# A change to a kernel

A Trainium2 kernel in raw Bass. Each change is traced through the code before it is run; then its result is given, and at the end why.

## The inputs

The reference program's inputs, by name, type and shape:

~~~text
x: float32 [32, 128, 256]
ctx_1024: float32 [32, 128, 256]
g_xattn: float32 [1]
g_ffn: float32 [1]
L0_ffn_routing_W: float32 [8, 256]
L0_ffn_expert_bias: float32 [8]
L0_ffn_sW1: float32 [256, 128]
L0_ffn_sb1: float32 [128]
L0_ffn_sW2: float32 [128, 256]
L0_ffn_sb2: float32 [256]
L0_ffn_rW1: float32 [8, 256, 128]
L0_ffn_rb1: float32 [8, 128]
L0_ffn_rW2: float32 [8, 128, 256]
L0_ffn_rb2: float32 [8, 256]
~~~

## The kernel

This version passes the check below. Parts that the changes do not touch are left out, as marked.

~~~python
from contextlib import ExitStack
import concourse.bass as bass
from concourse import mybir
ALU = mybir.AluOpType
ACT = mybir.ActivationFunctionType
AX = mybir.AxisListType
F32 = mybir.dt.float32
F16 = mybir.dt.float16
BF16 = mybir.dt.bfloat16
I32 = mybir.dt.int32
P = 128
BIG = 1e30
LN_EPS = 1e-5
QB = 4
LAG = 2
RING = 4
SEG = 16
ROWS = 4
CH = 4
def build_kernel(nc, x, ctx_in, g_xattn, g_ffn, routing_W, expert_bias, sW1, sb1, sW2, sb2,
                 rW1, rb1, rW2, rb2, out):
    B, S, DM = x.shape
    E, H = rW1.shape[0], rW1.shape[2]
    NE = E + 1
    NB = 6 * E + 3
    KT = DM // P
    NCH = B // CH
    W = S // QB
    LANES = P // (QB * QB)
    T = S + LAG * (QB - 1)
    TOK = CH * S
# ... lines 32 to 34 left out
    with ctx:
        def sb(name, shape, dt=F32):
            return ctx.enter_context(nc.sbuf_tensor(name, shape, dt))
        def sem(name):
            return ctx.enter_context(nc.semaphore(name))
# ... lines 40 to 55 stand in the diff
        ident = sb("ident", [P, P])
        identb = sb("identb", [P, P], BF16)
        identh = sb("identh", [P, P], F16)
        ones = sb("ones", [P, P])
# ... lines 60 to 62 left out
        sel3 = sb("sel3", [3 * E, E, P], BF16)
        arenaT = sb("arenaT", [P, S * S // 2])
        arenaD = sb("arenaD", [P, (W + 1) * T])
        arenaA = sb("arenaA", [P, T * W])
        arenaI = sb("arenaI", [P, T * W])
        arenaF = sb("arenaF", [P, (T + 1) * W + T * W // 2])
# ... lines 69 to 75 left out
        w1s = arenaT[:, KT * NE * H:2 * KT * NE * H]
# ... lines 77 to 93 left out
        x2T = arenaA[:, 0:2 * KT * TOK].bitcast(F16).rearrange("p (r k n) -> p r k n", r=2, k=2 * KT)
        xn2h = arenaA[:, 2 * KT * TOK:2 * KT * TOK + CH * DM // 2].bitcast(F16).rearrange("p (k d) -> p k d", k=CH)
        xn2l = arenaA[:, 2 * KT * TOK + CH * DM // 2:2 * KT * TOK + CH * DM].bitcast(F16).rearrange("p (k d) -> p k d", k=CH)
        xn2 = arenaD[:, 0:CH * DM].rearrange("p (k d) -> p k d", k=CH)
# ... lines 98 to 104 stand in the diff
        st = sb("st", [P, CH, 6])
        mv = sb("mv", [P, 2, CH, 2])
# ... lines 107 to 109 left out
        pidx = sb("pidx", [P, 1], I32)
# ... lines 111 to 122 left out
        neghalf = sb("neghalf", [P, CH])
        half = sb("half", [P, CH * E])
        rstd2 = sb("rstd2", [P, 2, CH])
        lg = sb("lg", [P, CH, E])
        mag = sb("mag", [P, CH, E])
# ... lines 128 to 135 stand in the diff
        oh2 = sb("oh2", [P, CH, E])
        a2 = sb("a2", [P, CH, E])
        gate = sb("gate", [P, CH, E])
# ... lines 139 to 141 left out
        cf = sb("cf", [P, CH, NB], BF16)
        cfb = cf[:, :, 0:6 * E].rearrange("p k (b e) -> p k b e", e=E)
        bias = sb("bias", [NB, DM], BF16)
        bank = [ctx.enter_context(nc.psum_tensor(f"bank{i}", [P, 512], F32)) for i in range(8)]
# ... lines 146 to 148 left out
        w_in, passed = sem("w_in"), sem("passed")
        spilled = [sem(f"spilled{i}") for i in range(NCH)]
        lane_c = sem("lane_c")
        prep_T, prep_c = sem("prep_T"), sem("prep_c")
        dstep = sem("dstep")
        stats, bbs, xn_r, xnT_ps, xnT_r = (sem(n) for n in ("stats", "bbs", "xn_r", "xnT_ps", "xnT_r"))
# ... lines 155 to 161 stand in the diff
        bulk, turned, cand_r, dV_r, tab_ps, tab_r, spread_r = (sem(n) for n in (
            "bulk", "turned", "cand_r", "dV_r", "tab_ps", "tab_r", "spread_r"))
        b_part, b_in = sem("b_part"), sem("b_in")
        zero_r, above_r, relu_r, part_r = (sem(n) for n in ("zero_r", "above_r", "relu_r", "part_r"))
        walk = sem("walk")
        vT, vTc, low_r = sem("vT"), sem("vTc"), sem("low_r")
        mask_r, al, x1_r, st2, mv2, ve, rs2, xn2_r, x2_ps, x2_r = (sem(n) for n in (
            "mask_r", "al", "x1_r", "st2", "mv2", "ve", "rs2", "xn2_r", "x2_ps", "x2_r"))
        lg_ps, lg_r, spa, spb, pw, rt, cfT_ps, cfT_r = (sem(n) for n in (
            "lg_ps", "lg_r", "spa", "spb", "pw", "rt", "cfT_ps", "cfT_r"))
        h_ps, h_r, cb_ps, hs_r, y_e, y_r, o_r, o_out = (sem(n) for n in (
# ... lines 173 to 178 left out
        N_W = 12
        pXT = [bank[k][:, 0:DM] for k in range(2)]
# ... lines 181 to 187 stand in the diff
        NSEG = S // SEG
# ... lines 189 to 195 stand in the diff
        pH = [bank[2][:, :], bank[3][:, :]]
        pCb = [bank[4][:, :], bank[7][:, :]]
        pY = [bank[5 + k // 2][:, DM * (k % 2):DM * (k % 2) + DM] for k in range(CH)]
        def col(tile, c, k):
            return tile[:, bass.ds(CH * c + k, 1)] if not isinstance(c, int) else tile[:, CH * c + k:CH * c + k + 1]
        def row(tile, c, k):
            if isinstance(c, int):
                return tile[:, CH * c + k, :]
            return tile[:, bass.ds(CH * c + k, 1), :].rearrange("p a n -> p (a n)")
        def hbuf(par, s):
            return (par + s) % 2
# ... lines 207 to 217 stand in the diff
                for r in range(2):
                    first(2 * n + r + 1, 1 - r)
                    second(2 * n + r, r)
            first(NCH - 1, 1)
# ... lines 222 to 259 left out
        def _(pool):
# ... lines 261 to 300 left out
            pool.wait_ge(dall, 16 * QB * QB)
            pool.dma_start(w1f[:, :, E, :], sW1.rearrange("(k p) h -> p k h", p=P)).then_inc(w_in, 16)
# ... lines 303 to 310 stand in the diff
            pool.dma_start(b2[E:NE, :], sb2.rearrange("(a h) -> a h", a=1)).then_inc(w_in, 16)
            pool.dma_start(rw[:, :], routing_W).then_inc(w_in, 16)
            pool.dma_start(ebias[:, :],
# ... lines 314 to 329 stand in the diff
                                        ALU.subtract).then_inc(b_part, 1)
            for n in range(NSEG):
# ... lines 332 to 358 left out
            for c in range(NCH):
# ... lines 360 to 363 left out
                nc.gpsimd.tensor_scalar(var2[:, 0, :], mv[:, 0, :, 1], LN_EPS, None, ALU.add).then_inc(ve, 1)
                pool.wait_ge(ve, NCH + c + 1)
                nc.gpsimd.tensor_tensor(rstd2[:, 0, :], var2[:, 0, :], neghalf[:, :], ALU.pow).then_inc(rs2, 1)
# ... lines 367 to 374 stand in the diff
            for c in range(NCH):
                act.dma_start(ct[:, CH * c:CH * c + CH, :], c_v[:, CH * c:CH * c + CH, :]).then_inc(c_in[c], 16)
            nc.scalar.preload_act_table_set("sqrt_and_others")
            def evacuate(c, par):
# ... lines 379 to 390 left out
            nc.scalar.preload_act_table_set("silu_and_others")
            act.wait_ge(w_in, 16 * 13)
# ... lines 393 to 410 stand in the diff
                    for k in range(CH):
                        act.wait_ge(x2_ps, CH * c + k + 1)
                        nc.scalar.copy(x2T[:, par, :, S * k:S * k + S],
                                       pX[k % 2].rearrange("p (k n) -> p k n", n=S)).then_inc(x2_r, 1)
                def softplus():
                    nc.scalar.preload_act_table_set("natural_log_exp_and_others")
                    act.wait_ge(lg_r, 2 * c + 2)
                    nc.scalar.activation(ex[:, :, :], mag[:, :, :], ACT.Exp, scale=-1.0).then_inc(spa, 1)
# ... lines 419 to 442 stand in the diff
                nc.scalar.copy(b2part[:, part, :], b2rest if part else b2[:, :]).then_inc(b_part, 1)
            for q in range(QB):
                nc.scalar.copy(spreadM[:, q, :].rearrange("p (g a b) -> p g a b", g=QB, a=QB),
                               ident[:, :].rearrange("p (g a b) -> p g a b", g=QB, a=QB)[:, :, q:q + 1, :]
                               .to_broadcast([P, QB, QB, LANES])).then_inc(spread_r, 1)
            for n in range(NSEG):
                here = slice(W * SEG * n, W * SEG * (n + 1))
                act.wait_ge(flag, SEG * (n + 1) + 1)
                nc.scalar.mul(cand[:, here], DL[:, here], -0.75).then_inc(turned, 1)
                if n >= 2:
# ... lines 453 to 459 stand in the diff
                i = S - ROWS * (n + 1)
                if n in (4, 8, 12):
                    lo, hi = PARTS[n // 4 - 1]
                    act.wait_ge(above_r, n // 4)
                    nc.scalar.activation(V2[:, lo:hi, 1:W + 1], candv[:, lo:hi, :], ACT.Relu).then_inc(relu_r, 1)
                act.wait_ge(tab_ps, n + 1)
# ... lines 466 to 473 stand in the diff
            def turn_chunk(c):
                pe.wait_ge(c_in[c], 16)
# ... lines 476 to 483 left out
            def square_distances(c):
                for k in range(CH):
# ... lines 486 to 492 left out
                    mm = nc.tensor.matmul(pAB[k], ones[:, :], sqs[:, c % 2, k, :], start=False, stop=True)
                    mm.then_inc(ab_r, 1)
            turn_chunk(0)
            for c in range(NCH):
                if c + 1 < NCH:
                    turn_chunk(c + 1)
                square_distances(c)
            pe.wait_ge(w_in, 16 * 13)
# ... lines 501 to 508 stand in the diff
                pe.wait_ge(dV_r, 2)
                if i < CUT:
# ... lines 511 to 513 left out
                for q in range(QB):
                    first = W * (i + LAG * q)
                    mm = nc.tensor.matmul(pTab[n % 4][:, q, :], spreadM[:, q, :], dV[:, first:first + ROWS * W],
# ... lines 517 to 521 left out
            def products(o, lhsT, rhs):
                for i in range(KT):
                    nc.tensor.matmul(o, lhsT(0, i), rhs(0, i), start=(i == 0), stop=False)
                    nc.tensor.matmul(o, lhsT(0, i), rhs(1, i), start=False, stop=False)
                    mm = nc.tensor.matmul(o, lhsT(1, i), rhs(0, i), start=False, stop=(i == KT - 1))
                return mm
# ... lines 528 to 537 stand in the diff
                        pe.wait_ge(x2_r, CH * c + k + 1)
                        for i, part in enumerate((xn2h, xn2l)):
                            for n in range(KT):
                                o = S * (KT * i + n)
                                mm = nc.tensor.transpose(pX[k % 2][:, o:o + S], part[:, k, P * n:P * n + P], identh[:, :])
                        mm.then_inc(x2_ps, 1)
                def logits():
                    pe.wait_ge(x2_r, CH * c + CH + 2)
                    for k in range(CH):
# ... lines 547 to 608 stand in the diff
            dve.wait_ge(consts, 4)
            nc.vector.tensor_scalar(qidx[:, :], pidx[:, :], 32 - LANES, None, ALU.bitwise_and).then_inc(dstep, 1)
            dve.wait_ge(dstep, 1)
            nc.vector.tensor_copy(qf[:, :], qidx[:, :]).then_inc(dstep, 1)
# ... lines 613 to 616 left out
            nc.vector.memset(R[:, :, :], BIG).then_inc(dstep, 1)
            nc.vector.memset(M[:, :, :], BIG).then_inc(dstep, 1)
            nc.vector.memset(left[:, :, :], 0.0).then_inc(dstep, 1)
            nc.vector.tensor_copy(identb[:, :], ident[:, :]).then_inc(dstep, 1)
# ... lines 621 to 627 stand in the diff
            nc.vector.tensor_copy(R[:, RING - 1, 0:1], edgeR[:, :]).then_inc(dstep, 1)
            nc.vector.memset(VH[:, S:S + 1], S - 1.0).then_inc(dstep, 1)
            def measure(c, par):
                dve.wait_ge(x_in[par], 8 * (c - par) + 16)
# ... lines 632 to 670 left out
            guard(NCH - 4)
            normalise(NCH - 1, 1)
            for c in range(NCH - 3, NCH):
                guard(c)
# ... lines 675 to 681 stand in the diff
                two = slice(2 * (m % 2), 2 * (m % 2) + 2)
                nc.vector.tensor_tensor(DL[:, W * (2 * m + 1):W * (2 * m + 3)].rearrange("p (t w) -> p t w", w=W),
                                        R[:, two, 0:W], R[:, two, 1:W + 1], ALU.is_le).then_inc(flag, 1)
            def left_flags(m):
                two = slice(2 * (m % 2), 2 * (m % 2) + 2)
                nc.vector.tensor_tensor(LF[:, W * (2 * m + 1):W * (2 * m + 3)].rearrange("p (t w) -> p t w", w=W),
                                        R[:, two, 0:W], M[:, two, 1:W + 1], ALU.is_lt).then_inc(flag, 1)
            for t in range(T):
# ... lines 690 to 696 left out
                nc.vector.tensor_tensor_scan(R[:, cur, :], M[:, cur, :], Dall[:, :, t], BIG, ALU.min,
                                             ALU.add).then_inc(costs, 1)
                if t % 2 and t >= 3:
                    dve.wait_ge(flag, t)
                nc.vector.stream_shuffle(M[:, last, 0:1], R[:, prev, W:W + 1], shift[1]).then_inc(mins, 1)
# ... lines 702 to 707 stand in the diff
            dve.wait_ge(bulk, 1)
            nc.vector.scalar_tensor_tensor(out=cand[:, W * TAIL:], in0=LF[:, W * (TAIL + 1):W * (T + 1)], scalar=-1000.0,
                                           in1=cand[:, W * TAIL:], op0=ALU.mult, op1=ALU.add).then_inc(bulk, 1)
# ... lines 711 to 726 left out
            nc.vector.tensor_tensor(dVv[:, CUT:T, :], V2[:, CUT:T, 1:W + 1], V2[:, CUT:T, 0:W],
                                    ALU.subtract).then_inc(dV_r, 1)
            dve.sem_inc(walk, 1)
            READY = {1: 1, ROWS + 1: 2, 2 * ROWS + 1: 4, 4 * ROWS + 1: 8, 8 * ROWS + 1: 16, 16 * ROWS + 1: 24,
# ... lines 731 to 737 stand in the diff
                dve.wait_ge(walk, S - i)
                nc.vector.scalar_tensor_tensor(out=junk[:, :], in0=iotaL[:, :], scalar=VH[:, i + 1:i + 2], in1=table[:, i, :],
                                               op0=ALU.is_le, op1=ALU.mult, accum_out=VH[:, i:i + 1]).then_inc(walk, 1)
            dve.wait_ge(walk, S)
            dve.sem_inc(walk, 1)
            dve.wait_ge(vT, 1)
# ... lines 744 to 750 stand in the diff
                    nc.vector.scalar_tensor_tensor(out=mask[:, k, :], in0=iotaS[:, :], scalar=col(hiC, c, k),
                                                   in1=row(lowm, c, k), op0=ALU.is_le,
                                                   op1=ALU.subtract).then_inc(mask_r, 1)
            def front(c, par):
                done = [0]
                def link(ins):
                    ins.then_inc(chain, 1)
                    done[0] += 1
                    dve.wait_ge(chain, LINKS * c + done[0])
# ... lines 760 to 766 stand in the diff
                    for k in (k0, k0 + 1):
                        nc.vector.bn_stats(st[:, k, :], row(xt, c, k)).then_inc(st2, 1)
                def moments():
                    dve.wait_ge(st2, CH * c + CH)
                    hold()
                    for k in range(CH):
                        nc.vector.bn_aggr(mv[:, 0, k, :], st[:, k, :]).then_inc(mv2, 1)
                def norm():
                    dve.wait_ge(mv2, CH * c + CH)
                    dve.wait_ge(rs2, NCH + c + 1)
# ... lines 777 to 785 stand in the diff
                                                   in1=ebias[:, :].unsqueeze(1).to_broadcast([P, CH, E]),
                                                   op0=ALU.mult, op1=ALU.add).then_inc(lg_r, 1)
                    dve.wait_ge(lg_r, 2 * c + 1)
                    nc.vector.scalar_tensor_tensor(out=mag[:, :, :], in0=lg[:, :, :], scalar=-1.0, in1=lg[:, :, :],
                                                   op0=ALU.mult, op1=ALU.max).then_inc(lg_r, 1)
                def soft():
                    dve.wait_ge(spa, 2 * c + 1)
                    link(nc.vector.tensor_scalar(usum[:, :, :], ex[:, :, :], 1.0, None, ALU.add))
                    link(nc.vector.scalar_tensor_tensor(out=uerr[:, :, :], in0=usum[:, :, :], scalar=1.0,
                                                        in1=ex[:, :, :], op0=ALU.subtract, op1=ALU.subtract))
                    dve.wait_ge(spa, 2 * c + 2)
# ... lines 797 to 820 stand in the diff
                    dve.wait_ge(rt, 4 * c + 2)
                    link(nc.vector.tensor_tensor(res[:, :, :], gate[:, :, :], cfb[:, :, 2, :], ALU.subtract))
                    nc.vector.tensor_copy(cfb[:, :, 1:6:4, :],
                                          res[:, :, :].unsqueeze(2).to_broadcast([P, CH, 2, E])).then_inc(rt, 1)
                    dve.wait_ge(rt, 4 * c + 3)
                    link(nc.vector.tensor_tensor(res[:, :, :], res[:, :, :], cfb[:, :, 1, :], ALU.subtract))
                    nc.vector.tensor_copy(cfb[:, :, 0, :], res[:, :, :]).then_inc(rt, 1)
                    assert done[0] == LINKS
# ... lines 829 to 856 stand in the diff
    import numpy as _np
# ... lines 858 to 870 left out
~~~

## The check

Each version is built for the chip and then run in the instruction-level simulator with its race detector on. The run must end, and the outputs must be finite and agree with the reference within bounds. A version can fail by a data race, a semaphore race, a deadlock, NaN or inf, wrong values, a read of memory that it has not written, or a refusal by the build. The simulator fills memory that was never written with NaN and refuses most reads of bytes that still belong to an earlier tile. The race detector takes semaphore waits and drains, with what follows from them, as order. Queue order serves between TensorE's matmuls and transposes, except in the row-tile case below; on another engine it does not order a compute instruction's write after an earlier compute instruction's read, whatever the distance. It also counts as data races, when nothing orders them, two engines on one PSUM bank and 32-partition quadrant, reads included; two matmuls from different row tiles of one tiling mode into one bank and quadrant; and two Pool instructions in which different Q7 cores both read or both write the same 16 partitions, the cores being counted from each operand's start partition. A wait on an engine's compute instruction covers its earlier compute instructions. Most reads of SBUF or PSUM bytes last written under another tensor's name are refused, padding included.

## Change 1, to the kernel above

~~~diff
--- before.py
+++ after.py
@@ -40,16 +40,25 @@
         xt = sb("xt", [P, B, DM])
         ct = sb("ct", [P, B, DM])
         w1 = sb("w1", [P, 2, KT, NE, H], F16)
-        w2 = sb("w2", [P, NE, DM])
+        w2 = sb("w2", [P, 2, NE, DM], F16)
         b1row = sb("b1row", [NE, H])
         b1 = sb("b1", [P, NE])
         b2 = sb("b2", [NE, DM])
         rw = sb("rw", [E, DM])
         rwT = sb("rwT", [P, 2, KT, E], F16)
         rwF = sb("rwF", [P, KT, E])
-        wsum = sb("wsum", [P, 2])
-        wscale = sb("wscale", [P, 2])
-        wback = sb("wback", [P, 2])
+        wsum = sb("wsum", [P, 5])
+        norm = sb("norm", [P, 5])
+        wscale = sb("wscale", [P, 4])
+        wback = sb("wback", [P, 4])
+        bound = sb("bound", [P, 2])
+        hscale = sb("hscale", [P, 1])
+        bscale = sb("bscale", [P, 1])
+        isE = sb("isE", [P, 1])
+        notE = sb("notE", [P, 1])
+        pf = sb("pf", [P, 1])
+        outg = sb("outg", [P, 1])
+        wjunk = sb("wjunk", [P, NE])
         ebias = sb("ebias", [P, E])
         gates = sb("gates", [P, 2])
         gtanh = sb("gtanh", [P, 2])
@@ -98,7 +107,10 @@
         hid = arenaD[:, CH * DM:CH * DM + 2 * TOK].rearrange("p (r n) -> p r n", r=2)
         hsc = arenaD[:, CH * DM + 2 * TOK:CH * DM + 4 * TOK].rearrange("p (r n) -> p r n", r=2)
         ot = arenaF[:, 0:CH * DM].rearrange("p (k d) -> p k d", k=CH)
-        hsh = arenaD[:, CH * DM + 4 * TOK:CH * DM + 5 * TOK]
+        HO = CH * DM + TOK
+        halves = arenaF[:, HO:HO + 3 * TOK].bitcast(F16).rearrange("p (r a n) -> p r a n", r=3, a=2)
+        w2f = arenaA[:, T * W - NE * DM:]
+        w2fv = w2f.rearrange("p (e d) -> p e d", e=NE)
         mask = arenaD[:, CH * DM + 5 * TOK:CH * DM + 6 * TOK].rearrange("p (k s) -> p k s", k=CH)
         cfT = arenaF[0:NB, CH * DM:CH * DM + TOK].bitcast(BF16).rearrange("p (r n) -> p r n", r=2)
         dVv = dV.rearrange("p (t w) -> p t w", w=W)
@@ -128,8 +140,8 @@
         ex = sb("ex", [P, CH, E])
         ln = sb("ln", [P, CH, E])
         sp = sb("sp", [P, CH, E])
-        root = sb("root", [P, CH, E])
-        m1 = sb("m1", [P, CH])
+        root = sb("root", [P, 2, CH])
+        m1 = sb("m1", [P, 2, CH])
         eq = sb("eq", [P, CH, E])
         i1 = sb("i1", [P, CH])
         oh = sb("oh", [P, CH, E])
@@ -155,7 +167,9 @@
         cT_ps, cT_r, sq_r, ab_r, d2_r, dst_r, dall = (sem(n) for n in (
             "cT_ps", "cT_r", "sq_r", "ab_r", "d2_r", "dst_r", "dall"))
         dall_init = sem("dall_init")
-        ysh, chain = sem("ysh"), sem("chain")
+        chain = sem("chain")
+        chosen = sem("chosen")
+        norms, hi2_r, hl_r, own_r = sem("norms"), sem("hi2_r"), sem("hl_r"), sem("own_r")
         w_split, wsum_r, wscale_r, rwF_r = sem("w_split"), sem("wsum_r"), sem("wscale_r"), sem("rwF_r")
         hi_r, lo_r, sqh_r = sem("hi_r"), sem("lo_r"), sem("sqh_r")
         flag, mins, costs = sem("flag"), sem("mins"), sem("costs")
@@ -181,7 +195,7 @@
         pCT = [bank[2 + k][:, 0:DM] for k in range(2)]
         pAB = [bank[CH + k][:, 0:S] for k in range(CH)]
         pPrep = bank[3]
-        pSum = bank[2][:, 0:2]
+        pSum = bank[2][:, 0:4]
         pTab = [bank[4 + k][:, :].rearrange("p (q w) -> p q w", q=QB) for k in range(4)]
         BEFORE = 9
         NTAB = S // ROWS
@@ -189,7 +203,7 @@
         TAIL = NSEG * SEG
         CUT = 3 * S // 4
         PARTS = [(CUT - 32 * (n + 1), CUT - 32 * n) for n in range(3)]
-        pE = [bank[0][:, 0:DM], bank[1][:, 0:DM]]
+        pE = [bank[k // 2][:, DM * (k % 2):DM * (k % 2) + DM] for k in range(CH)]
         pLg = bank[0][:, DM:DM + CH * E].rearrange("p (k e) -> p k e", e=E)
         pX = [bank[k][:, 0:DM].bitcast(F16) for k in range(2)]
         pC = bank[1][0:NB, 0:TOK // 2].bitcast(BF16)
@@ -207,11 +221,15 @@
         def schedule(eng, front, ffn):
             for part in front(0, 0):
                 part()
-            with eng.Fori(0, NCH // 2 - 1) as n:
-                ffn(2 * n, 0, front(2 * n + 1, 1))
+            ffn(0, 0, front(1, 1))
+            with eng.Fori(0, NCH // 2 - 2) as n:
                 ffn(2 * n + 1, 1, front(2 * n + 2, 0))
+                ffn(2 * n + 2, 0, front(2 * n + 3, 1))
+            ffn(NCH - 3, 1, front(NCH - 2, 0))
             ffn(NCH - 2, 0, front(NCH - 1, 1))
             ffn(NCH - 1, 1, [])
+        def first_chunk(c):
+            return isinstance(c, int) and c == 0
         def pipeline(eng, first, second):
             first(0, 0)
             with eng.Fori(0, NCH // 2 - 1) as n:
@@ -303,8 +321,8 @@
             for k in range(KT):
                 pool.dma_start(w1f[:, k, 0:E, :],
                                rW1[:, P * k:P * k + P, :].rearrange("e p h -> p e h")).then_inc(w_in, 16)
-            pool.dma_start(w2[:, E, :], sW2).then_inc(w_in, 16)
-            pool.dma_start(w2[:, 0:E, :], rW2.rearrange("e h d -> h e d")).then_inc(w_in, 16)
+            pool.dma_start(w2fv[:, E, :], sW2).then_inc(w_in, 16)
+            pool.dma_start(w2fv[:, 0:E, :], rW2.rearrange("e h d -> h e d")).then_inc(w_in, 16)
             pool.dma_start(b1row[0:E, :], rb1).then_inc(w_in, 16)
             pool.dma_start(b1row[E:NE, :], sb1.rearrange("(a h) -> a h", a=1)).then_inc(w_in, 16)
             pool.dma_start(b2[0:E, :], rb2).then_inc(w_in, 16)
@@ -314,16 +332,34 @@
                            expert_bias.rearrange("(a e) -> a e", a=1).to_broadcast([P, E])).then_inc(w_in, 16)
             pool.dma_start(gates[:, 0:1], g_xattn.rearrange("(a e) -> a e", a=1).to_broadcast([P, 1])).then_inc(w_in, 16)
             pool.dma_start(gates[:, 1:2], g_ffn.rearrange("(a e) -> a e", a=1).to_broadcast([P, 1])).then_inc(w_in, 16)
-            pool.wait_ge(wsum_r, 3)
-            nc.gpsimd.tensor_scalar(wsum[:, :], wsum[:, :], 1e-30, None, ALU.max).then_inc(wscale_r, 1)
+            count = [0]
+            def own(ins):
+                ins.then_inc(own_r, 1)
+                count[0] += 1
+                pool.wait_ge(own_r, count[0])
+            pool.wait_ge(wsum_r, 6)
+            own(nc.gpsimd.tensor_scalar(wsum[:, :], wsum[:, :], 1e-20, None, ALU.max))
+            own(nc.gpsimd.tensor_tensor(wscale[:, 0:3], wsum[:, 0:3], neghalf[:, 0:3], ALU.pow))
+            nc.gpsimd.tensor_scalar(wscale[:, 0:3], wscale[:, 0:3], 16384.0, None, ALU.mult).then_inc(wscale_r, 1)
+            own(nc.gpsimd.tensor_tensor(norm[:, :], wsum[:, :], half[:, 0:5], ALU.pow))
+            own(nc.gpsimd.tensor_scalar(bound[:, :], norm[:, 0:2], float(DM) ** 0.5, None, ALU.mult))
+            own(nc.gpsimd.tensor_tensor(bound[:, :], bound[:, :], norm[:, 3:5], ALU.add))
+            own(nc.gpsimd.tensor_scalar(bound[:, 1:2], bound[:, 1:2], 1.0, None, ALU.add))
+            own(nc.gpsimd.tensor_tensor(hscale[:, :], bound[:, 0:1], bound[:, 0:1], ALU.mult))
+            own(nc.gpsimd.tensor_tensor(hscale[:, :], hscale[:, :], bound[:, 1:2], ALU.mult))
+            own(nc.gpsimd.tensor_tensor(hscale[:, :], hscale[:, :], neghalf[:, 0:1], ALU.pow))
+            own(nc.gpsimd.tensor_scalar(hscale[:, :], hscale[:, :], 16384.0, None, ALU.mult))
             pool.wait_ge(wscale_r, 1)
-            nc.gpsimd.tensor_tensor(wscale[:, :], wsum[:, :], neghalf[:, 0:2], ALU.pow).then_inc(wscale_r, 1)
-            pool.wait_ge(wscale_r, 2)
-            nc.gpsimd.tensor_scalar(wscale[:, :], wscale[:, :], 16384.0, None, ALU.mult).then_inc(wscale_r, 1)
-            pool.wait_ge(w_split, 4)
+            nc.gpsimd.tensor_tensor(wscale[:, 3:4], wscale[:, 2:3], hscale[:, :], ALU.mult).then_inc(wscale_r, 1)
+            own(nc.gpsimd.tensor_tensor(bscale[:, :], isE[:, :], hscale[:, :], ALU.mult))
+            own(nc.gpsimd.tensor_tensor(bscale[:, :], bscale[:, :], notE[:, :], ALU.add))
+            nc.gpsimd.tensor_tensor(bscale[:, :], bscale[:, :], wscale[:, 2:3], ALU.mult).then_inc(wscale_r, 1)
+            pool.wait_ge(w_split, 6)
             nc.gpsimd.tensor_tensor(w1[:, 1, :, :, :].rearrange("p k e h -> p (k e h)"), w1s,
                                     w1[:, 0, :, :, :].rearrange("p k e h -> p (k e h)"), ALU.subtract).then_inc(w_split, 1)
             nc.gpsimd.tensor_tensor(rwT[:, 1, :, :], rwF[:, :, :], rwT[:, 0, :, :], ALU.subtract).then_inc(w_split, 1)
+            nc.gpsimd.tensor_tensor(w2[:, 1, :, :].rearrange("p e d -> p (e d)"), w2f,
+                                    w2[:, 0, :, :].rearrange("p e d -> p (e d)"), ALU.subtract).then_inc(w_split, 1)
             for part in range(2):
                 pool.wait_ge(b_part, 2 * part + 1)
                 nc.gpsimd.tensor_tensor(b2rest, b2rest if part else b2[:, :], b2part[:, part, :],
@@ -367,8 +403,8 @@
                 for k in range(CH):
                     pool.wait_ge(hi_r, CH * c + k + 1)
                     nc.gpsimd.tensor_tensor(xn2l[:, k, :], xn2[:, k, :], xn2h[:, k, :], ALU.subtract).then_inc(lo_r, 1)
-                pool.wait_ge(spb, c + 1)
-                nc.gpsimd.tensor_tensor(root[:, :, :], sp[:, :, :], half[:, :].rearrange("p (k e) -> p k e", e=E),
+                pool.wait_ge(chosen, c + 1)
+                nc.gpsimd.tensor_tensor(root[:, :, :], m1[:, :, :], half[:, 0:2 * CH].rearrange("p (a k) -> p a k", a=2),
                                         ALU.pow).then_inc(pw, 1)
         @block.scalar
         def _(act):
@@ -393,18 +429,27 @@
             nc.scalar.activation(w1s, arenaT[:, 0:KT * NE * H], ACT.Square, accum_out=wsum[:, 0:1]).then_inc(wsum_r, 1)
             act.wait_ge(prep_T, 1)
             nc.scalar.copy(rwF[:, :, :], pPrep[:, 0:KT * E].rearrange("p (k e) -> p k e", e=E)).then_inc(rwF_r, 1)
-            nc.scalar.copy(b1[:, :], pPrep[:, 32:32 + NE]).then_inc(prep_c, 1)
-            act.wait_ge(rwF_r, 1)
+            nc.scalar.copy(b1[:, :], pPrep[:, 32:32 + NE]).then_inc(rwF_r, 1)
+            act.wait_ge(rwF_r, 2)
+            nc.scalar.activation(wjunk[:, :], b1[:, :], ACT.Square, accum_out=wsum[:, 3:4]).then_inc(wsum_r, 1)
+            act.wait_ge(wsum_r, 2)
+            nc.scalar.activation(wjunk[:, 0:E], ebias[:, :], ACT.Square, accum_out=wsum[:, 4:5]).then_inc(wsum_r, 1)
+            nc.scalar.activation(w1s, w2f, ACT.Square, accum_out=wsum[:, 2:3]).then_inc(wsum_r, 1)
+            act.wait_ge(wsum_r, 4)
             nc.scalar.activation(w1s[:, 0:KT * E], rwF[:, :, :].rearrange("p k e -> p (k e)"), ACT.Square,
                                  accum_out=wsum[:, 1:2]).then_inc(wsum_r, 1)
             act.wait_ge(prep_T, 2)
-            nc.scalar.copy(wsum[:, :], pSum).then_inc(wsum_r, 1)
-            act.wait_ge(wscale_r, 3)
+            nc.scalar.copy(wsum[:, 0:4], pSum).then_inc(wsum_r, 1)
+            act.wait_ge(wscale_r, 1)
             nc.scalar.mul(w1s, arenaT[:, 0:KT * NE * H], wscale[:, 0:1]).then_inc(w_split, 1)
             nc.scalar.mul(rwF[:, :, :], rwF[:, :, :], wscale[:, 1:2]).then_inc(w_split, 1)
-            act.wait_ge(w_split, 2)
+            nc.scalar.mul(w2f, w2f, wscale[:, 2:3]).then_inc(w_split, 1)
+            act.wait_ge(w_split, 3)
             nc.scalar.copy(w1[:, 0, :, :, :].rearrange("p k e h -> p (k e h)"), w1s).then_inc(w_split, 1)
             nc.scalar.copy(rwT[:, 0, :, :], rwF[:, :, :]).then_inc(w_split, 1)
+            nc.scalar.copy(w2[:, 0, :, :].rearrange("p e d -> p (e d)"), w2f).then_inc(w_split, 1)
+            act.wait_ge(wscale_r, 3)
+            nc.scalar.mul(b2[:, :], b2[:, :], bscale[0:NE, 0:1]).then_inc(norms, 1)
             nc.scalar.activation(gtanh[:, :], gates[:, :], ACT.Tanh).then_inc(prep_c, 1)
             def front(c, par):
                 def turn():
@@ -419,24 +464,46 @@
                     act.wait_ge(spa, 2 * c + 1)
                     nc.scalar.activation(ln[:, :, :], ex[:, :, :], ACT.Ln, bias=1.0).then_inc(spa, 1)
                     nc.scalar.preload_act_table_set("silu_and_others")
-                def gates_T():
-                    act.wait_ge(cfT_ps, c + 1)
-                    nc.scalar.copy(cfT[:, par, :], pC).then_inc(cfT_r, 1)
-                return [None, None, None, turn, softplus, None, None, None, gates_T]
+                def high_halves():
+                    for k in range(CH):
+                        act.wait_ge(xn2_r, CH * c + k + 1)
+                        nc.scalar.copy(xn2h[:, k, :], xn2[:, k, :]).then_inc(hi_r, 1)
+                return [None, None, None, high_halves, turn, softplus, None, None, None]
+            def high(c, par, s):
+                if s >= 3:
+                    act.wait_ge(y_e, E * c + s - 2)
+                elif not first_chunk(c):
+                    if s == 2:
+                        act.wait_ge(y_r, CH * c)
+                    else:
+                        act.wait_ge(y_e, E * c + s - 1)
+                if s == 0:
+                    act.wait_ge(h_r, NE * c + 3)
+                    nc.scalar.mul(halves[:, 0, 0, :], hid[:, par, :], hscale[:, 0:1]).then_inc(hi2_r, 1)
+                else:
+                    act.wait_ge(hs_r, E * c + s + 1)
+                    nc.scalar.copy(halves[:, s % 3, 0, :], hsc[:, (s - 1) % 2, :]).then_inc(hi2_r, 1)
             def ffn(c, par, parts):
                 for s in range(NE):
-                    m = E * c + s - 1
+                    if s >= 1:
+                        high(c, par, s - 1)
+                    elif not first_chunk(c):
+                        high(c - 1, 1 - par, NE - 1)
                     act.wait_ge(h_ps, NE * c + s + 1)
+                    if s == 2:
+                        act.wait_ge(hl_r, NE * c + 1)
+                    elif s > 2:
+                        act.wait_ge(hs_r, E * c + s - 1)
+                    elif not first_chunk(c):
+                        act.wait_ge(hs_r, E * c + s)
+                    nc.scalar.activation(hid[:, hbuf(par, s), :], pH[hbuf(par, s)], ACT.Silu,
+                                         bias=b1[:, (s - 1) % NE:(s - 1) % NE + 1], scale=wback[:, 0:1]).then_inc(h_r, 1)
                     if s == 0:
-                        act.wait_ge(ysh, c + 1)
-                        nc.scalar.activation(hsh[:, :], pH[hbuf(par, s)], ACT.Silu, bias=b1[:, E:E + 1],
-                                             scale=wback[:, 0:1]).then_inc(h_r, 1)
-                    else:
-                        act.wait_ge(hs_r, m + 1)
-                        nc.scalar.activation(hid[:, (s - 1) % 2, :], pH[hbuf(par, s)], ACT.Silu,
-                                             bias=b1[:, s - 1:s], scale=wback[:, 0:1]).then_inc(h_r, 1)
-                    if parts and parts[s]:
+                        act.wait_ge(cfT_ps, c + 1)
+                        nc.scalar.copy(cfT[:, par, :], pC).then_inc(cfT_r, 1)
+                    if parts:
                         parts[s]()
+            act.wait_ge(norms, 1)
             for part in range(3):
                 if part:
                     act.wait_ge(b_part, 2 * part)
@@ -453,7 +520,7 @@
                     act.wait_ge(cand_r, 2 * n - 2)
                 nc.scalar.mul(turnedLF[:, n % 2, :], LF[:, W * (SEG * n + 1):W * (SEG * (n + 1) + 1)],
                               -1000.0).then_inc(turned, 1)
-            act.wait_ge(w_split, 5)
+            act.wait_ge(w_split, 7)
             act.wait_ge(b_in, 16 * 9)
             act.wait_ge(cand_r, 2 * NSEG)
             for n in range(NTAB):
@@ -466,8 +533,9 @@
                 nc.scalar.copy(table[:, i:i + ROWS, :].rearrange("p i (q w) -> p q i w", q=QB),
                                pTab[n % 4].rearrange("p q (i w) -> p q i w", i=ROWS)).then_inc(tab_r, 1)
             act.wait_ge(vTc, 2)
-            act.wait_ge(prep_c, 3)
+            act.wait_ge(prep_c, 2)
             schedule(act, lambda c, par: [f or (lambda: None) for f in front(c, par)], ffn)
+            high(NCH - 1, 1, NE - 1)
         @block.tensor
         def _(pe):
             pe.wait_ge(consts, 3)
@@ -501,8 +569,8 @@
             for k in range(KT):
                 nc.tensor.transpose(pPrep[:, E * k:E * k + E], rw[:, P * k:P * k + P], ident[0:E, 0:E])
             nc.tensor.transpose(pPrep[:, 32:32 + NE], b1row[:, :], ident[0:NE, 0:NE]).then_inc(prep_T, 1)
-            pe.wait_ge(wsum_r, 2)
-            nc.tensor.matmul(pSum, ones[:, :], wsum[:, :], start=True, stop=True).then_inc(prep_T, 1)
+            pe.wait_ge(wsum_r, 5)
+            nc.tensor.matmul(pSum, ones[:, :], wsum[:, 0:4], start=True, stop=True).then_inc(prep_T, 1)
             pe.wait_ge(spread_r, QB)
             for n in range(NTAB):
                 i = S - ROWS * (n + 1)
@@ -528,10 +596,9 @@
             def front(c, par):
                 def align(k):
                     pe.wait_ge(mask_r, CH * c + k + 1)
-                    if k == 0:
+                    if k == CH // 2:
                         pe.wait_ge(cfT_r, c + 1)
-                    pe.wait_ge(x1_r, CH * c + k + 1)
-                    nc.tensor.matmul(pE[k % 2], mask[:, k, :], row(ct, c, k), start=True, stop=True).then_inc(al, 1)
+                    nc.tensor.matmul(pE[k], mask[:, k, :], row(ct, c, k), start=True, stop=True).then_inc(al, 1)
                 def turn():
                     for k in range(CH):
                         pe.wait_ge(lo_r, CH * c + k + 1)
@@ -547,62 +614,64 @@
                         mm = products(pLg[:, k, :], lambda half, i: x2T[:, par, KT * half + i, S * k:S * k + S],
                                  lambda half, i: rwT[:, half, i, :])
                     mm.then_inc(lg_ps, 1)
-                def gates_T():
-                    pe.wait_ge(rt, 4 * c + 4)
-                    pe.sem_inc(passed, 1)
+                return [lambda: (align(0), align(1)), lambda: (align(2), align(3)), None, None, turn, logits,
+                        None, None, None]
+            def gates_T(c):
+                pe.wait_ge(rt, 4 * c + 4)
+                pe.sem_inc(passed, 1)
+                for k in range(CH):
+                    mm = nc.tensor.transpose(pC[:, S * k:S * k + S], cf[:, k, :], identb[:, :])
+                mm.then_inc(cfT_ps, 1)
+            def second(c, par, s):
+                if s == 0:
+                    pe.wait_ge(o_r, CH * c + CH)
                     for k in range(CH):
-                        mm = nc.tensor.transpose(pC[:, S * k:S * k + S], cf[:, k, :], identb[:, :])
-                    mm.then_inc(cfT_ps, 1)
-                return [lambda: (align(0), align(1)), lambda: (align(2), align(3)), None, turn, logits,
-                        None, None, None, gates_T]
+                        nc.tensor.matmul(pY[k], cfT[:, par, S * k:S * k + S], bias[:, :],
+                                         start=(k % 2 == 0), stop=False, skip_group_check=True)
+                pe.wait_ge(hl_r, NE * c + s + 1)
+                for k in range(CH):
+                    for a, b in ((0, 0), (0, 1), (1, 0)):
+                        mm = nc.tensor.matmul(pY[k], halves[:, s % 3, a, S * k:S * k + S], w2[:, b, (s - 1) % NE, :],
+                                              start=False, stop=(s == NE - 1 and a == 1), skip_group_check=True)
+                    if s == NE - 1:
+                        mm.then_inc(y_r, 1)
+                if s < NE - 1:
+                    mm.then_inc(y_e, 1)
             def ffn(c, par, parts):
-                def second(s):
-                    if s == 0:
-                        pe.wait_ge(h_r, NE * c + s + 3)
-                        pe.wait_ge(o_r, CH * c + CH)
-                        for k in range(CH):
-                            nc.tensor.matmul(pY[k], cfT[:, par, S * k:S * k + S], bias[:, :],
-                                             start=(k % 2 == 0), stop=False, skip_group_check=True)
-                    else:
-                        pe.wait_ge(hs_r, E * c + s + 2)
-                    for k in range(CH):
-                        lhs = hsh[:, S * k:S * k + S] if s == 0 else hsc[:, (s - 1) % 2, S * k:S * k + S]
-                        mm = nc.tensor.matmul(pY[k], lhs, w2[:, (s - 1) % NE, :], start=False, stop=(s == NE - 1),
-                                              skip_group_check=True)
-                        if s == NE - 1:
-                            mm.then_inc(y_r, 1)
-                    if s == 0:
-                        mm.then_inc(ysh, 1)
-                    elif s < NE - 1:
-                        mm.then_inc(y_e, 1)
                 for s in range(NE):
                     pe.wait_ge(h_r, NE * c + s + 1)
                     if s == 0:
                         pe.wait_ge(x2_r, CH * c + CH + 2)
-                    if s >= 1:
-                        if s == 1:
-                            pe.wait_ge(cfT_r, c + 2)
-                        pe.wait_ge(hs_r, E * c + s)
-                        nc.tensor.matmul(pCb[(s - 1) % 2], sel3[:, s - 1, :], cfT[0:3 * E, par, :],
-                                         start=True, stop=True).then_inc(cb_ps, 1)
                     mm = products(pH[hbuf(par, s)], lambda half, i: w1[:, half, i, (s - 1) % NE, :],
                                   lambda half, i: x2T[:, par, KT * half + i, :])
                     mm.then_inc(h_ps, 1)
                     if s >= 1:
-                        second(s - 1)
-                    if parts and parts[s]:
+                        if s == 1:
+                            pe.wait_ge(cfT_r, c + 2)
+                        if s >= 2 or not first_chunk(c):
+                            pe.wait_ge(hs_r, E * c + s - 1)
+                        nc.tensor.matmul(pCb[(s - 1) % 2], sel3[:, s - 1, :], cfT[0:3 * E, par, :],
+                                         start=True, stop=True).then_inc(cb_ps, 1)
+                    if s >= 2:
+                        second(c, par, s - 2)
+                    elif not first_chunk(c):
+                        second(c - 1, 1 - par, NE + s - 2)
+                    if s == 0:
+                        gates_T(c)
+                    if parts:
                         parts[s]()
-                second(NE - 1)
             pe.wait_ge(vTc, 2)
-            pe.wait_ge(w_split, 6)
+            pe.wait_ge(w_split, 9)
             pe.wait_ge(b_in, 16 * 9)
             schedule(pe, lambda c, par: [f or (lambda: None) for f in front(c, par)], ffn)
+            second(NCH - 1, 1, NE - 2)
+            second(NCH - 1, 1, NE - 1)
         @block.vector
         def _(dve):
             def hold():
                 dve.sem_inc(passed, 1)
-            for s_, n_ in ((xnT_r, 2), (cT_r, 2), (dst_r, CH), (d2_r, CH), (h_r, 2), (hs_r, 2),
-                           (ysh, 1), (o_r, CH), (x1_r, 2), (x2_r, 2), (cfT_r, 1), (mins, 1)):
+            for s_, n_ in ((xnT_r, 2), (cT_r, 2), (dst_r, CH), (d2_r, CH), (h_r, 2), (hs_r, 1),
+                           (o_r, CH), (x1_r, 2), (x2_r, 2), (cfT_r, 1), (mins, 1)):
                 dve.sem_inc(s_, n_)
             dve.sem_inc(o_out, 16)
             nc.vector.memset(arenaD[:, :], BIG).then_inc(dall_init, 1)
@@ -621,7 +690,10 @@
             nc.vector.tensor_copy(identh[:, :], ident[:, :]).then_inc(dstep, 1)
             nc.vector.memset(cf[:, :, :], 1.0).then_inc(dstep, 1)
             nc.vector.memset(VH[:, :], 0.0).then_inc(dstep, 1)
-            dve.wait_ge(dstep, 12)
+            nc.vector.tensor_copy(pf[:, :], pidx[:, :]).then_inc(dstep, 1)
+            dve.wait_ge(dstep, 13)
+            nc.vector.tensor_scalar(isE[:, :], pf[:, :], float(E), None, ALU.is_equal).then_inc(dstep, 1)
+            nc.vector.tensor_scalar(notE[:, :], pf[:, :], float(E), None, ALU.not_equal).then_inc(dstep, 1)
             dve.wait_ge(dall_init, 1)
             nc.vector.tensor_scalar(Dall[:, 0, :], Dall[:, 0, :], 0.0, edgeD[:, 0:1], ALU.mult,
                                     ALU.add).then_inc(dall_init, 1)
@@ -675,7 +747,7 @@
             dve.wait_ge(consts, 10)
             nc.vector.tensor_scalar(iotaJ, iotaJ, base[:, 0:1], None, ALU.add).then_inc(dstep, 1)
             dve.wait_ge(dall, 16 * QB * QB)
-            dve.wait_ge(dstep, 15)
+            dve.wait_ge(dstep, 18)
             dve.sem_inc(costs, 1)
             nc.vector.tensor_tensor(DL[:, 0:W], R[:, RING - 1, 0:W], R[:, RING - 1, 1:W + 1], ALU.is_le).then_inc(flag, 1)
             def diagonal_flags(m):
@@ -702,6 +774,7 @@
             dve.wait_ge(costs, T + 1)
             diagonal_flags(T // 2 - 1)
             left_flags(T // 2 - 1)
+            dve.wait_ge(w_split, 9)
             dve.wait_ge(flag, T + 1)
             nc.vector.scalar_tensor_tensor(out=cand[:, W * TAIL:], in0=DL[:, W * TAIL:W * T], scalar=-0.75,
                                            in1=iotaJ[:, W * TAIL:], op0=ALU.mult, op1=ALU.add).then_inc(bulk, 1)
@@ -731,7 +804,7 @@
                      24 * ROWS + 1: 32}
             for i in range(S - 1, 0, -1):
                 if i == S // 2:
-                    dve.wait_ge(wscale_r, 3)
+                    dve.wait_ge(wscale_r, 2)
                     nc.vector.reciprocal(wback[:, :], wscale[:, :]).then_inc(prep_c, 1)
                 if S - i in READY:
                     dve.wait_ge(tab_r, READY[S - i])
@@ -744,7 +817,7 @@
             for tile, o in ((hiC, 0), (loC, P)):
                 nc.vector.tensor_copy(tile[:, :].rearrange("p (g u) -> p g u", g=QB),
                                       pPrep[:, o:o + P].rearrange("p (g u) -> p g u", g=QB)[:, :, 0:LANES]).then_inc(vTc, 1)
-            LINKS = 17
+            LINKS = 18
             def masks(c):
                 for k in range(CH):
                     dve.wait_ge(low_r, CH * c + k + 1)
@@ -760,7 +833,7 @@
                 def add(k0):
                     for k in (k0, k0 + 1):
                         dve.wait_ge(al, CH * c + k + 1)
-                        nc.vector.scalar_tensor_tensor(out=row(xt, c, k), in0=pE[k % 2], scalar=gtanh[:, 0:1],
+                        nc.vector.scalar_tensor_tensor(out=row(xt, c, k), in0=pE[k], scalar=gtanh[:, 0:1],
                                                        in1=row(xt, c, k), op0=ALU.mult, op1=ALU.add).then_inc(x1_r, 1)
                     dve.wait_ge(x1_r, CH * c + k0 + 4)
                     hold()
@@ -777,9 +850,6 @@
                     for k in range(CH):
                         nc.vector.tensor_scalar(xn2[:, k, :], row(xt, c, k), mv[:, 0, k, 0:1], rstd2[:, 0, k:k + 1],
                                                 ALU.subtract, ALU.mult).then_inc(xn2_r, 1)
-                    for k in range(CH):
-                        dve.wait_ge(xn2_r, CH * c + k + 1)
-                        nc.vector.tensor_copy(xn2h[:, k, :], xn2[:, k, :]).then_inc(hi_r, 1)
                 def logit():
                     dve.wait_ge(lg_ps, c + 1)
                     nc.vector.scalar_tensor_tensor(out=lg[:, :, :], in0=pLg, scalar=wback[:, 1:2],
@@ -797,24 +867,29 @@
                     link(nc.vector.tensor_tensor(ln[:, :, :], ln[:, :, :], uerr[:, :, :], ALU.subtract))
                     nc.vector.scalar_tensor_tensor(out=sp[:, :, :], in0=lg[:, :, :], scalar=0.0, in1=ln[:, :, :],
                                                    op0=ALU.max, op1=ALU.add).then_inc(spb, 1)
-                def top(v, hot):
-                    link(nc.vector.tensor_reduce(m1[:, :], v[:, :, :], AX.X, ALU.max))
-                    link(nc.vector.tensor_tensor(eq[:, :, :], v[:, :, :], m1[:, :].unsqueeze(2).to_broadcast([P, CH, E]),
+                def top(v, hot, n):
+                    link(nc.vector.tensor_reduce(m1[:, n, :], v[:, :, :], AX.X, ALU.max))
+                    link(nc.vector.tensor_tensor(eq[:, :, :], v[:, :, :], m1[:, n, :].unsqueeze(2).to_broadcast([P, CH, E]),
                                                  ALU.is_equal))
                     link(nc.vector.tensor_tensor(eq[:, :, :], eq[:, :, :], rank[:, :, :], ALU.mult))
                     link(nc.vector.tensor_reduce(i1[:, :], eq[:, :, :], AX.X, ALU.max))
                     link(nc.vector.tensor_tensor(hot[:, :, :], rank[:, :, :],
                                                  i1[:, :].unsqueeze(2).to_broadcast([P, CH, E]), ALU.is_equal))
-                def choices():
+                def first_choice():
                     dve.wait_ge(spb, c + 1)
-                    top(sp, oh)
+                    top(sp, oh, 0)
                     link(nc.vector.scalar_tensor_tensor(out=a2[:, :, :], in0=oh[:, :, :], scalar=-BIG,
                                                         in1=sp[:, :, :], op0=ALU.mult, op1=ALU.add))
-                    top(a2, oh2)
-                    link(nc.vector.tensor_tensor(oh[:, :, :], oh[:, :, :], oh2[:, :, :], ALU.add))
+                def second_choice():
+                    top(a2, oh2, 1)
+                    dve.sem_inc(chosen, 1)
                 def gating():
                     dve.wait_ge(pw, c + 1)
-                    nc.vector.tensor_tensor(gate[:, :, :], oh[:, :, :], root[:, :, :], ALU.mult).then_inc(rt, 1)
+                    for n, hot in enumerate((oh, oh2)):
+                        link(nc.vector.scalar_tensor_tensor(out=hot[:, :, :], in0=hot[:, :, :], scalar=hscale[:, 0:1],
+                                                            in1=root[:, n, :].unsqueeze(2).to_broadcast([P, CH, E]),
+                                                            op0=ALU.mult, op1=ALU.mult))
+                    nc.vector.tensor_tensor(gate[:, :, :], oh[:, :, :], oh2[:, :, :], ALU.add).then_inc(rt, 1)
                     dve.wait_ge(rt, 4 * c + 1)
                     nc.vector.tensor_copy(cfb[:, :, 2:5, :],
                                           gate[:, :, :].unsqueeze(2).to_broadcast([P, CH, 3, E])).then_inc(rt, 1)
@@ -829,28 +904,48 @@
                 def next_masks():
                     if not isinstance(c, int) or c + 1 < NCH:
                         masks(c + 1)
-                return [lambda: add(0), lambda: (add(2), moments()), norm, None, logit, soft, choices, gating,
-                        next_masks]
+                return [lambda: add(0), lambda: (add(2), moments()), norm, None, None,
+                        lambda: (logit(), soft(), first_choice()), second_choice, gating, next_masks]
+            def low(c, par, s):
+                dve.wait_ge(hi2_r, NE * c + s + 1)
+                if s == 0:
+                    nc.vector.scalar_tensor_tensor(out=halves[:, 0, 1, :], in0=hid[:, par, :], scalar=hscale[:, 0:1],
+                                                   in1=halves[:, 0, 0, :], op0=ALU.mult,
+                                                   op1=ALU.subtract).then_inc(hl_r, 1)
+                else:
+                    nc.vector.tensor_tensor(halves[:, s % 3, 1, :], hsc[:, (s - 1) % 2, :], halves[:, s % 3, 0, :],
+                                            ALU.subtract).then_inc(hl_r, 1)
+            def results(c):
+                dve.wait_ge(o_out, 16 * c + 16)
+                for k in range(CH):
+                    dve.wait_ge(y_r, CH * c + k // 2 * 2 + 2)
+                    nc.vector.scalar_tensor_tensor(out=ot[:, k, :], in0=pY[k], scalar=outg[:, 0:1], in1=row(xt, c, k),
+                                                   op0=ALU.mult, op1=ALU.add).then_inc(o_r, 1)
             def ffn(c, par, parts):
                 for s in range(NE):
                     if s >= 1:
-                        m = E * c + s - 1
+                        low(c, par, s - 1)
                         dve.wait_ge(h_r, NE * c + s + 3)
-                        dve.wait_ge(cb_ps, m + 1)
+                        dve.wait_ge(cb_ps, E * c + s)
                         if s >= 3:
-                            dve.wait_ge(y_e, (E - 1) * c + s - 2)
-                        nc.vector.tensor_tensor(hsc[:, (s - 1) % 2, :], hid[:, (s - 1) % 2, :], pCb[(s - 1) % 2],
+                            dve.wait_ge(hl_r, NE * c + s - 1)
+                        elif not first_chunk(c):
+                            dve.wait_ge(hl_r, NE * c + s - 2)
+                        nc.vector.tensor_tensor(hsc[:, (s - 1) % 2, :], hid[:, hbuf(par, s), :], pCb[(s - 1) % 2],
                                                 ALU.mult).then_inc(hs_r, 1)
-                    if parts and parts[s]:
+                        if s == 1 and not first_chunk(c):
+                            results(c - 1)
+                    elif not first_chunk(c):
+                        low(c - 1, 1 - par, NE - 1)
+                    if parts:
                         parts[s]()
-                dve.wait_ge(o_out, 16 * c + 16)
-                for k in range(CH):
-                    dve.wait_ge(y_r, CH * c + k // 2 * 2 + 2)
-                    nc.vector.scalar_tensor_tensor(out=ot[:, k, :], in0=pY[k], scalar=gtanh[:, 1:2], in1=row(xt, c, k),
-                                                   op0=ALU.mult, op1=ALU.add).then_inc(o_r, 1)
-            dve.wait_ge(prep_c, 3)
+            dve.wait_ge(prep_c, 2)
+            nc.vector.tensor_tensor(outg[:, :], gtanh[:, 1:2], wback[:, 3:4], ALU.mult).then_inc(prep_c, 1)
             masks(0)
             schedule(dve, lambda c, par: [f or (lambda: None) for f in front(c, par)], ffn)
+            low(NCH - 1, 1, NE - 1)
+            dve.wait_ge(prep_c, 3)
+            results(NCH - 1)
 _INS = ['x', 'ctx_1024', 'g_xattn', 'g_ffn', 'L0_ffn_routing_W', 'L0_ffn_expert_bias', 'L0_ffn_sW1', 'L0_ffn_sb1',
         'L0_ffn_sW2', 'L0_ffn_sb2', 'L0_ffn_rW1', 'L0_ffn_rb1', 'L0_ffn_rW2', 'L0_ffn_rb2']
 def kernel(**inputs):
~~~

### Trace

1. Hunks, in order.
- Buffers: `w2` becomes F16 with two halves. `wsum`, `norm`, `wscale` and `wback` are widened or added, as are `bound`, `hscale`, `bscale`, `isE`, `notE`, `pf`, `outg` and `wjunk`.
- Views: `hsh` goes; `halves` sits in arenaF; `w2f` sits at the end of arenaA.
- `root` and `m1` become [P, 2, CH]. Semaphores `ysh` out; `chosen`, `norms`, `hi2_r`, `hl_r`, `own_r` in.
- PSUM: `pSum` is 4 columns. `pE` changes from banks 0 and 1 to four slices, `bank[k // 2]`.
- `schedule`: chunk 0 is peeled and the loop shifted.
- Pool: `w2fv` DMAs, a longer scale chain, a third split subtract, and `pow` on `m1`.
- ACT: more squares, b2 scaling, `high_halves`, `high`, a new `ffn`.
- PE: `align` loses its `x1_r` wait; `gates_T` moves; `second` lags by two steps.
- DVE: head counts, `isE`/`notE`, a `w_split` wait, `top`, `low`, `results`, a new `ffn`.

2. Sizes. `parts` has nine entries, so NE=9 and E=8. `pY` slices two DM per 512-column bank, so DM=256 and KT=2. Taking S=128 and H=128: TOK=512, W=32, T=134. `halves` runs from HO=1536 to 3072 of arenaF's 6464 columns, after `ot` (0 to 1024) and `cfT` (1024 to 1536). `w2f` takes columns 1984 to 4288 of arenaA. No overlap among the live views.

3. Can a later arenaA user overwrite `w2f` before Pool's subtract has read it? If `cand` lies there (its definition is left out), ACT writes it by `nc.scalar.mul(cand[:, here], ...)`. Before that loop, ACT at part 1 does `act.wait_ge(b_part, 2 * part)`. Its second count is Pool's `b2rest` subtract, issued after the w2 subtract, and a wait on an engine's compute instruction covers its earlier compute instructions. The DVE tail has `dve.wait_ge(w_split, 9)`. Closed.

4. Setup counts. `wsum_r`: w1 gives 1, b1 2, ebias 3, w2f 4, rw 5, copy 6. PE waits 5 and Pool 6. `w_split`: three muls, three copies, three Pool subtracts make 9. Pool waits 6, which ACT reaches after `wscale_r` 1, so ACT's later wait on 3 makes no cycle. `prep_c`: tanh and reciprocal give 2, `outg` 3; the waits match. `dstep` grows by `pf`, `isE`, `notE`: 15 becomes 18, as written. DVE's `wback` reciprocal waits `wscale_r` 2, which covers column 3.

5. Does Pool read `isE` before DVE writes it? Pool is past `dall`. DVE's `dall_init` arithmetic and its later measurements follow `isE` in its stream, though the DMA side of that chain is left out. Nothing printed contradicts the order.

6. Scaling. Gates carry `hscale`, the shared hidden goes through `hscale`, and `bscale` gives the shared b2 row wscale2·hscale and the others wscale2. `outg` divides by wscale3 = wscale2·hscale. The algebra is consistent, and 16384 leaves fp16 headroom.

7. FFN counts. `h_r` starts at 2, so PE at step g waits g+1, meaning silu g-2 is done, the last user of that `pH` buffer. `hs_r` starts at 1. At s=3, c=0, the cb matmul waits 2, meaning hsc(0,1) is done, the last reader of that `pCb` bank. At s=1, c=1, it waits 8: hsc(0,7), the same buffer. `second(c, s)` waits `hl_r` ≥ 9c+s+1, exactly low(c,s). `high` at s=3 waits `y_e` ≥ 8c+1, second(c,0), which frees `halves` slot 0. At s=2 of a later chunk it waits `y_r` ≥ 4c, the last s=8 user of slot 2. These hold.

8. `results` reads `pY` two per bank, and its wait is `CH * c + k // 2 * 2 + 2`, so both writers of a bank finish before either slice is read.

9. The same question for the new `pE`. Bank 0 now holds `pE[0]` in columns 0 to 255 and `pE[1]` in 256 to 511; bank 1 holds `pE[2]` and `pE[3]`. PE's first part is `(align(0), align(1))`. In `align(k)` the waits are `mask_r, CH * c + k + 1` and, only for k=2, `cfT_r`. The matmul increments `al`. The old `pe.wait_ge(x1_r, ...)` is gone.

10. DVE's `add(0)` for k=0 does `dve.wait_ge(al, CH * c + k + 1)`. For c=0 that is al ≥ 1, met when align(0) completes. It then reads `in0=pE[0]`, bank 0, all 128 partitions. align(1) writes `pE[1]`, also bank 0 and all four quadrants. Does anything order the two? `masks(0)` raises `mask_r` to 4 before `add`, so align(1) is held by no DVE action that follows the read. The read waits for al 1, not 2. `x1_r` after k=0 is awaited by no later `align`. Nothing lies between.

11. Could disjoint columns excuse it? The Trainium skill's PSUM page states that a TensorE write and a VectorE read on one bank and quadrant collide even at disjoint columns. The former layout put k=0 and k=1 in separate banks, so waiting on `al` one at a time was then sufficient. The same pattern recurs at k=2, where align(3) shares bank 1, and in every chunk.

12. Other users of banks 0 and 1 briefly. `pC` in bank 1 is read by ACT, and align(2) waits `cfT_r` for it. Next-chunk masks come after `logit` in DVE order, so align(0) follows the read of `pLg`. These close.

13. Forecast: arithmetic, counts and the step-by-step handshakes close as far as printed. The access in steps 9 to 10 is unordered on every schedule and is met in chunk 0's front, before any FFN work. The expected first failure is a PSUM bank conflict between DVE's read of `pE[0]` and PE's write of `pE[1]`.

Verdict before the run: it fails with a data race (chance of passing: 6 in 100).

### Result

The version failed with a data race.

~~~text
PsumBankConflict: PSUM bank conflict (core 0): DVE READ(bank0) and the earlier PE WRITE(bank0) both use PSUM bank 0, partitions 0-31, and nothing orders them: the earlier instruction is PE instruction #360 and engine DVE is only synchronized with PE instructions through #359.
Prior Instruction I-2170 :  PE Matmult wait:S[mask_r]>=2 out=[dt.float32@bank0_set+256:[[512, 128], [1, 256]]] in=[dt.float32@ct_set+256:[[8192, 128], [1, 256]], dt.float32@arenaD_set+3712:[[4422, 128], [1, 128]]] start_tensor_calc=True stop_tensor_calc=True tile_size=(128, 128) tile_position=(0, 0)  update:S[al]++1
Current Instruction I-5596 : DVE TensorScalarPtr wait:S[al]>=1 out=[dt.float32@xt_set:[[8192, 128], [1, 256]]] in=[dt.float32@bank0_set:[[512, 128], [1, 256]], dt.float32@gtanh_set:[[2, 128], [1, 1]], dt.float32@xt_set:[[8192, 128], [1, 256]]] op0=AluOpType.mult reverse0=False op1=AluOpType.add reverse1=False apply_transpose=False is_tensor_scalar_addr=False is_scalar_tensor_tensor=True is_tensor_tensor_scan=False negate_second_output=False  update:S[x1_r]++1
~~~

## Trying a fix

Steps 9 to 11 found this fault. PE #360 is `align(1)`, released by mask_r>=2, writing columns 256 to 511 of bank0. DVE I-5596 is `add(0)`, reading columns 0 to 255 after al>=1, hence synchronized only through #359. The read must wait for both matmuls of its bank, for k=0 and k=2 alike.

~~~diff
--- before.py
+++ after.py
@@ -833,5 +833,5 @@
                 def add(k0):
                     for k in (k0, k0 + 1):
-                        dve.wait_ge(al, CH * c + k + 1)
+                        dve.wait_ge(al, CH * c + k0 + 2)
                         nc.vector.scalar_tensor_tensor(out=row(xt, c, k), in0=pE[k], scalar=gtanh[:, 0:1],
                                                        in1=row(xt, c, k), op0=ALU.mult, op1=ALU.add).then_inc(x1_r, 1)
~~~

`k0` is 0 or 2, so each read now waits for `al` to count both matmuls of its bank. Neither matmul awaits `x1_r`, and their masks are raised before `add`, so the new count adds no cycle. The next chunk's aligns follow masks issued after these reads. Counts for `halves`, `hid`, `hsc` and the lagged `second` close on recount. The main risk is a later fault that the first hid, in the FFN or left-out lines. Chance of passing: 85 in 100.

The patched version passed the check.

The run confirms that waiting for `al` to reach `CH * c + k0 + 2` removes the conflict, in the simulator; the patched version was not run on a chip. It cures the fault at both banks with the order each bank needs. It gives up only the overlap of the first read with the second matmul of the pair, and keeps the rest of the change. The later fault that the try named as its main risk did not appear. `results` already waits per bank.

## Why change 1 failed

The deciding rule is on the Trainium skill's PSUM page: order accesses by bank and quadrant, not by address. Before the change `pE` alternated between `bank[0]` and `bank[1]`, and `pe.wait_ge(x1_r, CH * c + k + 1)` kept k=2 behind the read of k=0. The page reports `PSUM_COLLISION` and wrong data where such a read and write overlap, so a chip could show both.

The trace in hindsight. Steps 9 and 10 decided it, and they hold; step 11 gave the rule. The counts recheck: `halves` at 1536 to 3072, `w2f` at 1984 to 4288, `wsum_r` 6, `w_split` 9, `dstep` 18.

The message's 4422-column row of arenaD is (W + 1) * T for the W=32 and T=134 of step 2, and its 256-column slices agree with DM=256. Steps 3 and 5 rested partly on left-out lines, and the fp16 headroom in step 6 was asserted; the pass of the patched version, which keeps those lines, shows no fault there in the simulator. The recurrence at k=2 and k=3 in step 11 never gave a message of its own; the patched wait covers it as well.

To carry over. When PSUM tiles that were alternated between banks are packed two to a bank, check each read against every matmul into the same bank and quadrant, and not only against the one that wrote its own columns. Either the read waits for that matmul, or the matmul waits for the read.
